# A change to a kernel

A Trainium2 kernel in raw Bass for eight cores. Each change is traced through the code before it is run; then its result is given, and at the end why.

## The inputs

From the reference program:

~~~python
kernel_name = 'mk_adj_preln_d4_adj_r2_ec4d1a'
~~~

The reference program's inputs, by name, type and shape, before any split over the cores:

~~~text
x: float32 [8, 1024, 128]
adj: int32 [8, 1024, 1024]
nodemask: float32 [8, 1024]
L0_gnn_weight: float32 [3, 128, 128]
L0_gnn_w_ih: float32 [384, 128]
L0_gnn_w_hh: float32 [384, 128]
L0_gnn_b_ih: float32 [384]
L0_gnn_b_hh: float32 [384]
L1_gnn_Wq: float32 [128, 128]
L1_gnn_Wk: float32 [128, 128]
L1_gnn_Wv: float32 [128, 128]
L1_gnn_Wo: float32 [128, 128]
L1_gnn_bo: float32 [128]
L2_gnn_W: float32 [128, 128]
L2_gnn_a: float32 [256, 1]
L3_gnn_W: float32 [128, 128]
L3_gnn_a: float32 [256, 1]
~~~

## The kernel

This version passes the check below. Parts that the changes do not touch are left out, as marked.

~~~python
from contextlib import ExitStack
from itertools import zip_longest
import concourse.bass as bass
from concourse import mybir
F32, BF16, F16, I32 = mybir.dt.float32, mybir.dt.bfloat16, mybir.dt.float16, mybir.dt.int32
ACT = mybir.ActivationFunctionType
ALU = mybir.AluOpType
P = 128
G, N, D = 8, 1024, 128
T = N // P
HALF = N // 2
TH = T // 2
LAYERS = 3
HEADS, HD = 8, 16
PAIRS = HEADS // 2
SLOT = 32
PARTS = 3
Q_BLOCKS = (0, 0, 1)
K_BLOCKS = (1, 0, 0)
ROWS = HD * len(Q_BLOCKS)
TOPS = 2
GROUP = P // 2
REST = HD * 2 * (PAIRS - 1)
TOP_UNIT = 64.0
LOW_TOP = -float(2 ** 21)
UNITS = 2 * PAIRS
ROW_BANKS, SCORE_BANKS = 3, 4
LAG = T // 2
UNIT_STEPS = T * PAIRS + LAG
AHEAD = 6
SLOPE = 0.2
EPS = 1e-5
NO_EDGE = -float(2 ** 100)
LOWEST = -3.0e38
LOW_F2 = -float(2 ** 70)
YBUFS, GBUFS = 8, 4
STEPS = 2 * T
RELUS_AHEAD = 4
TOP_AT = 5
NORM_FIRST = 3
WARM_START, WARM_SCORES, WARM_NORM, WARM_HALF = 21, 6, 20, 10
WARM_MAXIMA, WARM_ROWS = (7, 5), 4
WEXT = D + 3
PER_BANK = 3
STAGES = T
H_SCALE = float(2 ** 12)
PROBS = 16
OW = 132
GRU_COLS = {"ident": P, "wih_t": 3 * D, "w0_t": LAYERS * D, "whh_t": 3 * D, "bih": 3, "bhh": 3}
LATE_COLS = {"gat_wt": 2 * D, "gat_a": 4, "gat_arep": 4 * P, "wq": P + REST, "wk": P + REST, "wv": D, "wo": D,
             "wo_last": 2 * D, "bo": D, "slot_sum": P, "row_parts": 3}
def columns_of(tile, widths):
    at = 0
    for width in widths.values():
        yield tile[:, at:at + width]
        at += width
def build(nc, x, adj, adj_t, nodemask, gru_pack, late_pack, gat_w, out):
    with ExitStack() as ctx:
        def sb(name, shape, dt=F32):
            return ctx.enter_context(nc.sbuf_tensor(name, shape, dt))
        def sem(name):
            return ctx.enter_context(nc.semaphore(name))
        gru_s = sb("gru_s", [P, sum(GRU_COLS.values())])
        late_s = sb("late_s", [P, sum(LATE_COLS.values())])
        ident_s, wih_s, w0t_s, whh_s, bih_s, bhh_s = columns_of(gru_s, GRU_COLS)
        w0t_s = w0t_s.rearrange("p (l d) -> p l d", l=LAYERS)
        gwt_s, ga_s, garep_s, wq_s, wk_s, wv_s, wo_s, wo_last_s, bo_s, slotsum_s, rowparts_s = columns_of(late_s, LATE_COLS)
        gwt_s = gwt_s.rearrange("p (k d) -> p k d", k=2)
        ga_s = ga_s.rearrange("p (k c) -> p k c", k=2)
        garep_s = garep_s.rearrange("p (k c n) -> p k c n", k=2, c=2)
        wo_last_s = wo_last_s.rearrange("p (b d) -> p b d", b=2)
        brz_s = sb("brz_s", [P, 3])
        nbz_s = sb("nbz_s", [P, 1])
        gw_s = sb("gw_s", [P, 2, WEXT])
        warep_s = sb("warep_s", [P, 2, 2, P])
        identb_s = sb("identb_s", [P, P], BF16)
        minus_s = sb("minus_s", [PARTS, P], BF16)
        alone_col = sb("alone_col", [P, T], BF16)
        alone_row = sb("alone_row", [1, N], BF16)
        top_parts = sb("top_parts", [P, T, PARTS], BF16)
        top_row = sb("top_row", [PARTS, N], BF16)
        mask_s = sb("mask_s", [P, T])
        ones_s = sb("ones_s", [P, P])
        identh_s = sb("identh_s", [P, P], F16)
        minus_ident = sb("minus_ident", [P, P], F16)
        minus_lows = sb("minus_lows", [P, P], F16)
        ones_b = sb("ones_b", [P, PARTS], BF16)
        all_but_one = sb("all_but_one", [PARTS, 1])
        lone = sb("lone", [PARTS, N], BF16)
        top_units = sb("top_units", [TOPS, N], F16)
        rowsq = sb("rowsq", [P, 2])
        bound = sb("bound", [P, 2])
        grow = sb("grow", [P, 2])
        product = sb("product", [P, 1])
        shrink = sb("shrink", [P, 1])
        hsum = sb("hsum", [P, 2])
        vsum = sb("vsum", [1, HEADS, HD])
        vrest = sb("vrest", [1, HEADS, HD])
        vparts = sb("vparts", [1, PARTS, HEADS, SLOT], BF16)
        vsum_rows = sb("vsum_rows", [PARTS, HEADS, SLOT], BF16)
        edge01 = sb("edge01", [P, T, N], F16)
        noedge = sb("noedge", [P, T, N], BF16)
# ... lines 103 to 114 left out
        work = sb("work", [P, PROBS, HALF])
        q_rows = sb("q_rows", [P, PAIRS, N], F16)
        k_rows = sb("k_rows", [P, PAIRS, N], F16)
        qp = sb("qp", [P, 2, N], F16)
        kp = sb("kp", [P, 2, N], F16)
        vp = sb("vp", [P, T, HEADS, SLOT])
        rowmax = sb("rowmax", [P, 2, PAIRS, 2 * T])
        maxrest = sb("maxrest", [P, 2, 2 * TH])
        maxpart = sb("maxpart", [P, 2, 2 * TOPS * TH], F16)
# ... lines 124 to 134 left out
        psum = ctx.enter_context(nc.psum_tensor("banks", [P, 8, HALF], F32))
        halves = (slice(0, HALF), slice(HALF, N))
        quarters = (slice(0, HALF // 2), slice(HALF // 2, HALF))
        def two_banks(k):
            return psum[:, k:k + 2, :].rearrange("p a b -> p (a b)")
# ... lines 140 to 145 left out
        ctx_all = xn[:, :, :].rearrange("p t d -> p (t d)")
        squares = q_rows[:, PAIRS - 1, 0:4 * (P + REST)].bitcast(F32).rearrange("p (k c) -> p k c", k=2)
        f1row = qp[:, :, :].rearrange("p a n -> p (a n)").bitcast(F32)
        qmask_s, kmask_s, kunit_s = (rowparts_s[:, i:i + 1] for i in range(3))
# ... lines 150 to 154 left out
        WH_BANKS = len(wh_banks[0])
        f1_bank, f2_bank = (4, 7), (5, 6)
        last_sums, spread = 7, (4, 5, 6, 7)
        def score_bank(u):
            return (4, 7)[u % 2] if u < T else (4, 7, 5, 6)[u % 4]
        def sums(k, half):
            b = (bank_b, bank_a)[half][k][0]
            return psum[:, b:b + 2, 0:2 * OW].rearrange("p b (t c) -> p b t c", c=OW)
        gru_in, late_in = sem("gru_in"), sem("late_in")
        consts_ready, filled_s, folded, wfold_psum, wfold_ready = (
            sem(n) for n in ("consts_ready", "filled", "folded", "wfold_psum", "wfold_ready"))
        CONSTS, FILLS = 6, 14
        edge_ready, noedge_t_ready = sem("edge_ready"), sem("noedge_t_ready")
        x_in, stored = sem("x_in"), sem("stored")
        names = ("chain var_ready rstd_ready norm_ready turned hT_ready "
                 "hs_ready hnat_ready hi_ready lo_ready agg_ready aggT_ready hn_ready r_ready "
                 "n_ready z_ready rT_ready zT_ready wT_ready t_ready nT_ready h_ready back_ready "
                 "rowsq_ready sumsq_psum sumsq_saved bounded grow_ready product_ready shrink_ready weights_grown units_in "
                 "first_ready first_hi_ready rows0_ready proj_ready part1_ready rest_ready part2_ready rows_in maxpart_ready maxrow_ready rowmax_done "
                 "later_low later_rows hsum_ready crossed_in lone_psum lone_ready vsum_psum vsum_saved vsum_cut vsum_in "
                 "slot_ready slot_free v_psum v_ready score_ready prob_ready pv_done pair_saved "
                 "wh_psum wh_ready f2_ready f1_psum f1_ready fcol_saved alone_ready alone_psum alone_saved "
                 "small less_one top_ready top_psum toprow_ready gscore_ready relu_ready arg_ready gprob_ready "
                 "gpv_step gout_ready elu_out result_ready mask_in divided ctx_in rcp_ready spread_ready last_divided wo_ready gfold_ready").split()
        S = {n: sem(n) for n in names}
        stage_in = [sem(f"stage_in{k}") for k in range(STAGES)]
        stage_used = [sem(f"stage_used{k}") for k in range(STAGES)]
        max_in = [sem(f"max_in{u}") for u in range(UNITS)]
        def row_uses(unit):
            hp, half = divmod(unit, 2)
            return [("row", unit, hp, half * TH + i, a, h) for i in range(TH) for a in range(2) for h in range(2)]
        lead_uses = row_uses(0) + [("max", 0)] + row_uses(1)[:AHEAD]
        step_uses = row_uses(1)[AHEAD:]
        for unit in range(2, UNITS):
            rows = row_uses(unit)
            step_uses += rows[:2] + [("max", unit - 1)] + rows[2:]
        step_uses += [("max", UNITS - 1)] + [("sum", hp) for hp in range(PAIRS - 1)]
        slot_order = lead_uses + step_uses + [("sum", PAIRS - 1), ("wo",)]
        slot_at = {u: n for n, u in enumerate(slot_order)}
        def slot_bank(n):
            return n % ROW_BANKS
        def score_at(n):
            return ROW_BANKS + n % SCORE_BANKS
        def streams(step):
            at = [(half, *divmod(step - half * LAG, T)) for half in range(2)]
            return [(half, hp, kt) for half, hp, kt in at if step >= half * LAG and hp < PAIRS]
        jobs = [(step, half, hp, kt, a) for step in range(UNIT_STEPS) for a in (0, 1) for half, hp, kt in streams(step)]
        first_job = [sum(1 for j in jobs if j[0] < step) for step in range(UNIT_STEPS + 1)]
        def unit_ends(step):
            return [2 * hp + half for half, hp, kt in streams(step) if kt == T - 1]
        FIRST_ROWS = ((0, 0, 0), (1, 0, 2), (1, 1, 1))
        LATER_ROWS = 4
        rest_bank = ((3, 7), (5, 6))
        block = ctx.enter_context(nc.Block())
        gru_loads = [(gru_s[:], gru_pack)]
        late_loads = [(late_s[:], late_pack), (gw_s[:, :, 0:D], gat_w)]
        ROW_LOADS = 2 * (len(Q_BLOCKS) + len(K_BLOCKS))
        def rows_of(eng, keys, part):
            blocks, src, dst = ((Q_BLOCKS, qp, q_rows), (K_BLOCKS, kp, k_rows))[keys]
            eng.wait_ge(S[("part1_ready", "part2_ready")[part]], 2 * (keys + 1))
            for n, p in enumerate(blocks):
                if p == part:
                    for a in range(2):
                        eng.dma_start(dst[a * GROUP + n * HD:a * GROUP + (n + 1) * HD, 1:PAIRS, :],
                                      src[a * REST // 2:(a + 1) * REST // 2, part, :]).then_inc(S["rows_in"], 16)
        @block.sync
        def _(sp):
# ... lines 222 to 238 left out
            for a in range(2):
                for hp in range(1, PAIRS):
                    sp.dma_start(k_rows[a * GROUP + ROWS:a * GROUP + ROWS + TOPS, hp, :], top_units[:, :]).then_inc(S["units_in"], 16)
            def contexts(hp):
                sp.wait_ge(S["divided"], hp + 1)
                for j in range(4):
                    row = (2 * hp + j % 2) * HD
                    sp.dma_start(ctx_all[row:row + HD, halves[j // 2]], ctxn[SLOT * j:SLOT * j + HD, hp, :]).then_inc(S["ctx_in"], 16)
            def maxima_in(unit):
                hp, half = divmod(unit, 2)
                sp.wait_ge(S["maxrow_ready"], unit + 1)
                for a in range(2):
                    row = a * GROUP + ROWS
                    sp.dma_start(q_rows[row:row + TOPS, hp, halves[half]],
                                 maxrow[a * TOPS * TH:(a + 1) * TOPS * TH, unit % 2, :]).then_inc(max_in[unit], 16)
            for p in range(2):
                for keys in range(2):
# ... lines 256 to 258 left out
            sp.dma_start(vsum_rows[:, :, :], vparts[:, :, :, :]).then_inc(S["vsum_in"], 16)
            for unit in range(1, UNITS):
                maxima_in(unit)
            for hp in range(PAIRS - 1):
                contexts(hp)
            for h in range(2):
# ... lines 265 to 271 left out
            def deviations(*hs):
                for h in hs:
                    c = slice(h * TH, (h + 1) * TH)
                    norms[0] += 1
                    pool.wait_ge(S["var_ready"], norms[0])
                    pool.tensor_tensor(rstd[:, c], var[:, c], minus_half[:, c], ALU.pow).then_inc(S["rstd_ready"], 1)
# ... lines 278 to 324 left out
        def _(dve):
            v = nc.vector
            links = [0]
            def link(ins):
                links[0] += 1
                ins.then_inc(S["chain"], 1)
                dve.wait_ge(S["chain"], links[0])
            def chain():
                at = [0]
                def mark(ins):
                    links[0] += 1
                    ins.then_inc(S["chain"], 1)
                    at[0] = links[0]
                def before():
                    dve.wait_ge(S["chain"], at[0])
                return mark, before
            norms = [0]
            def normalise_steps(h, summed=False):
                ts = range(h * TH, (h + 1) * TH)
                c = slice(h * TH, (h + 1) * TH)
                mark, before = chain()
                if not summed:
                    for t in ts:
                        last = v.bn_stats(stats[:, t, :], xs[:, t, :])
                    mark(last)
                    yield
                    before()
                for t in ts:
                    last = v.bn_aggr(mv[:, t, :], stats[:, t, :])
                mark(last)
# ... lines 355 to 360 left out
                dve.wait_ge(S["rstd_ready"], n)
                for t in ts:
                    v.tensor_scalar(xn[:, t, :], xs[:, t, :], mv[:, t, 0:1], rstd[:, t:t + 1],
                                    ALU.subtract, ALU.mult).then_inc(S["norm_ready"], 1)
            def normalise(*hs, summed=False):
                for _ in zip_longest(*(normalise_steps(h, summed) for h in hs)):
                    pass
            def flat(tiles, h):
                return tiles[:, h * TH:(h + 1) * TH, :].rearrange("p t d -> p (t d)")
            dve.wait_ge(x_in, 16)
            normalise(0, 1)
            for h in range(2):
                dve.wait_ge(S["norm_ready"], TH * (h + 1))
                v.tensor_scalar(hs[:, halves[h]], flat(xn, h), 0.0, H_SCALE, ALU.max, ALU.mult).then_inc(S["hs_ready"], 1)
            dve.wait_ge(gru_in, 16 * len(gru_loads))
            v.tensor_tensor(brz_s[:], bih_s[:], bhh_s[:], ALU.add).then_inc(consts_ready, 1)
            dve.wait_ge(consts_ready, 1)
            v.tensor_scalar(nbz_s[:], brz_s[:, 1:2], -1.0, None, ALU.mult).then_inc(consts_ready, 1)
            for t in range(T):
                dve.wait_ge(stage_in[t], 16)
                v.tensor_scalar(edge01[:, t, :], stage[:, t, :], 0.0, None, ALU.not_equal).then_inc(edge_ready, 1)
                if t == 0:
                    for h in range(2):
                        dve.wait_ge(S["hi_ready"], h + 1)
                        v.tensor_tensor(h_lo[:, halves[h]], hs[:, halves[h]], h_hi[:, halves[h]], ALU.subtract
                                        ).then_inc(S["lo_ready"], 1)
            def no_edges(*ts):
                for t in ts:
                    v.tensor_scalar(noedge[:, t, :], stage[:, t, :], 0.0, NO_EDGE, ALU.is_le, ALU.mult
                                    ).then_inc(stage_used[t], 1)
# ... lines 391 to 394 left out
            for l in range(LAYERS):
# ... lines 396 to 401 left out
                if l == 1:
                    no_edges(*range(4, T))
                    dve.wait_ge(late_in, 16 * len(late_loads))
                    for keys in range(2):
                        v.tensor_tensor_reduce(squares[:, keys, :], w_rows[keys], w_rows[keys], 1.0, 0.0, ALU.mult, ALU.add,
# ... lines 407 to 430 left out
            for t in range(T):
                dve.wait_ge(stage_used[t], 1)
            def empty(use):
                n, kind = slot_at[use], use[0]
                bank = slot_bank(n)
                dve.wait_ge(S["slot_ready"], n + 1)
                if kind == "row":
                    _, unit, hp, t, a, h = use
                    if n >= 2:
                        dve.wait_ge(S["slot_free"], n - 1)
                    v.tensor_tensor_reduce(junk[:, n % 2, 0:HALF], psum[:, bank, :], noedge[:, t, halves[h]], 1.0, LOWEST,
                                           ALU.add, ALU.max, rowmax[:, h, hp, a * T + t:a * T + t + 1]
                                           ).then_inc(S["slot_free"], 1)
                elif kind == "max":
                    unit = use[1]
                    if unit >= 2:
                        dve.wait_ge(max_in[unit - 2], 16 * 2)
                    v.tensor_copy(maxrow[:, unit % 2, :], psum[0:2 * TOPS * TH, bank, :].bitcast(F16)[:, 0:P]
                                  ).then_inc(S["slot_free"], 1)
                    dve.wait_ge(S["slot_free"], n + 1)
                    dve.sem_inc(S["maxrow_ready"], 1)
                elif kind == "sum":
                    hp = use[1]
                    if hp:
                        dve.wait_ge(S["slot_free"], slot_at[("sum", hp - 1)] + 1)
                    link(v.reciprocal(rl[:], psum[:, bank, :]))
                    v.tensor_tensor(ctxn[:, hp, :], pvs[:, hp, :], rl[:], ALU.mult).then_inc(S["slot_free"], 1)
                    dve.wait_ge(S["slot_free"], n + 1)
                    dve.sem_inc(S["divided"], 1)
            def last_contexts():
                n = slot_at[("sum", PAIRS - 1)]
                hp = PAIRS - 1
                dve.wait_ge(S["slot_ready"], n + 1)
                link(v.reciprocal(rcp[:], psum[:, last_sums, 0:4 * TH]))
                v.tensor_copy(rl[:].rearrange("p (c r) -> p c r", r=SLOT), rcp[:, :, None].to_broadcast([P, 4 * TH, SLOT])
                              ).then_inc(S["rcp_ready"], 1)
                def divide(i):
                    c = slice(i * P, (i + 1) * P)
                    dve.wait_ge(S["spread_ready"], i + 1)
                    v.tensor_tensor(ctxn[:, hp, c], pvs[:, hp, c], psum[:, spread[i], 0:P], ALU.mult).then_inc(S["last_divided"], 1)
                def add(i):
                    dve.wait_ge(S["wo_ready"], i + 1)
                    x_i = xs[:, i:T:TH, :]
                    link(v.tensor_tensor(x_i, psum[:, i, 0:2 * P].rearrange("p (h d) -> p h d", h=2), x_i, ALU.add))
                    for t in (i, i + TH):
                        last = v.bn_stats(stats[:, t, :], xs[:, t, :])
                    return last
# ... lines 478 to 481 left out
                link(last)
            def cut_maxima(unit):
                hp, half = divmod(unit, 2)
                tops = [rowmax[:, h, hp, :].rearrange("p (a t) -> p a t", a=2)[:, :, half * TH:(half + 1) * TH] for h in range(2)]
                rest = maxrest[:, unit % 2, :].rearrange("p (a t) -> p a t", a=2)
                parts = maxpart[:, unit % 2, :].rearrange("p (a c t) -> p a c t", a=2, c=TOPS)
                dve.wait_ge(S["slot_free"], slot_at[("row", unit, hp, half * TH + TH - 1, 1, 1)] + 1)
                link(v.scalar_tensor_tensor(out=rest, in0=tops[0], scalar=LOW_TOP, in1=tops[1], op0=ALU.max, op1=ALU.max))
                link(v.tensor_scalar(parts[:, :, 0, :], rest, 1.0 / TOP_UNIT, None, ALU.mult))
                v.scalar_tensor_tensor(out=parts[:, :, 1, :], in0=parts[:, :, 0, :], scalar=-TOP_UNIT, in1=rest,
                                       op0=ALU.mult, op1=ALU.add).then_inc(S["maxpart_ready"], 1)
            dve.wait_ge(noedge_t_ready, T)
            for use in slot_order[:-2]:
                if use == ("max", 0):
                    cut_maxima(0)
                    dve.wait_ge(S["product_ready"], 1)
                    v.reciprocal(shrink[:], product[:]).then_inc(S["shrink_ready"], 1)
                empty(use)
                if use[0] == "row" and use[1] >= 1 and use[3:] == ((use[1] % 2) * TH + TH - 1, 1, 1):
                    cut_maxima(use[1])
            dve.wait_ge(S["slot_free"], slot_at[("row", 1, 0, T - 1, 1, 1)] + 1)
            link(v.tensor_tensor(gm[:], rowmax[:, 0, 0, 0:T], rowmax[:, 1, 0, 0:T], ALU.max))
            v.tensor_scalar(alone_col[:], gm[:], NO_EDGE / 2, NO_EDGE, ALU.is_lt, ALU.mult).then_inc(S["alone_ready"], 1)
            dve.wait_ge(late_in, 16 * len(late_loads))
            link(v.tensor_tensor(xs[:, :, :], xs[:, :, :], bo_s[:, None, :].to_broadcast([P, T, D]), ALU.add))
            last_contexts()
            normalise(0, 1, summed=True)
            for k in range(2):
                def row_maxima(t):
                    v.tensor_tensor_reduce(junk[:, t % 2, :], two_banks(f2_bank[0]), noedge[:, t, :], 1.0, LOW_F2,
                                           ALU.add, ALU.max, mf2[:, t:t + 1]).then_inc(S["rowmax_done"], 1)
# ... lines 513 to 526 left out
                def exponent(u):
                    dve.wait_ge(S["gscore_ready"], k * STEPS + u + 1)
                    dve.wait_ge(S["relu_ready"], k * STEPS + u + 1)
                    y = gy[:, u % YBUFS, :]
                    v.scalar_tensor_tensor(out=y, in0=psum[:, score_bank(u), :], scalar=fcol[:, u % T, 2:3], in1=y,
                                           op0=ALU.add, op1=ALU.add).then_inc(S["arg_ready"], 1)
# ... lines 533 to 598 left out
        def _(act):
            a = nc.scalar
            def turn_in(k, banks=(0, 1), hs=(0, 1)):
                for h in hs:
                    act.wait_ge(S["turned"], 2 * k + h + 1)
                    a.activation(hT[:, h * HALF:(h + 1) * HALF], psum[:, banks[h], :], ACT.Relu).then_inc(S["hT_ready"], 1)
# ... lines 605 to 612 left out
            for l in range(LAYERS):
# ... lines 614 to 617 left out
                for h in range(2):
# ... lines 619 to 624 left out
                    a.activation(zT[:, c], psum[:, 6 + h, :], ACT.Sigmoid, bias=brz_s[:, 1:2]).then_inc(S["zT_ready"], 1)
                    a.activation(wT[:, c], psum[:, 6 + h, :], ACT.Sigmoid, bias=nbz_s[:], scale=-1.0).then_inc(S["wT_ready"], 1)
                    act.wait_ge(S["t_ready"], 2 * l + h + 1)
                    a.activation(nT[:, c], tT[:, c], ACT.Tanh, bias=bih_s[:, 2:3]).then_inc(S["nT_ready"], 1)
# ... lines 629 to 647 left out
            def part(keys, h, p):
                out = (qp, kp)[keys][0:REST, p, halves[h]]
                act.wait_ge(S[("proj_ready", "rest_ready")[p]], 2 * keys + h + 1)
                a.copy(out, psum[0:REST, rest_bank[keys][h], :]).then_inc(S[("part1_ready", "part2_ready")[p]], 1)
            act.wait_ge(noedge_t_ready, T)
            for i, (keys, h, bank) in enumerate(FIRST_ROWS):
                act.wait_ge(S["first_ready"], i + 1)
                if keys:
                    a.activation(first_hi[:, i, :], psum[:, bank, :], ACT.Identity, bias=kunit_s).then_inc(S["first_hi_ready"], 1)
                else:
                    a.copy(first_hi[:, i, :], psum[:, bank, :]).then_inc(S["first_hi_ready"], 1)
            act.wait_ge(S["v_psum"], 2)
            a.copy(vp[:, :, :, 0:HD], two_banks(5).rearrange("p (t h d) -> p t h d", t=T, h=HEADS)).then_inc(S["v_ready"], 1)
            n = len(FIRST_ROWS)
            act.wait_ge(S["first_ready"], n + 1)
            a.copy(first_hi[:, n, :], psum[:, LATER_ROWS, :]).then_inc(S["first_hi_ready"], 1)
            part(0, 0, 0)
            act.wait_ge(S["later_low"], 1)
            a.copy(q_rows[:, 0, halves[1]], psum[:, LATER_ROWS, :]).then_inc(S["later_rows"], 1)
            part(0, 1, 0)
            for h in range(2):
                part(1, h, 0)
            for h in range(2):
                a.activation(workn[:, h, 0:HALF], hT[:, halves[h]], ACT.Copy, accum_out=hsum[:, h:h + 1]).then_inc(S["hsum_ready"], 1)
            for keys in range(2):
                for h in range(2):
                    part(keys, h, 1)
            act.wait_ge(S["vsum_psum"], 1)
            a.copy(vsum[:], psum[0:1, LATER_ROWS, 0:D].rearrange("p (h d) -> p h d", h=HEADS)).then_inc(S["vsum_saved"], 1)
            def save(unit):
                hp, half = divmod(unit, 2)
                rows = slice(half * GROUP, (half + 1) * GROUP)
                act.wait_ge(S["pv_done"], hp * T + half * LAG + T)
                a.copy(pvs[rows, hp, :], psum[rows, 7, :]).then_inc(S["pair_saved"], 1)
            act.wait_ge(S["shrink_ready"], 1)
            for n, (step, half, hp, kt, _) in enumerate(jobs):
                act.wait_ge(S["score_ready"], n + 1)
                if n >= PROBS:
                    act.wait_ge(S["pv_done"], jobs[n - PROBS][0] + 1)
                a.activation(work[:, n % PROBS, :], psum[:, score_at(n), :], ACT.Exp, scale=shrink[:]).then_inc(S["prob_ready"], 1)
                if step >= 2 and n == first_job[step] + 1:
                    for unit in unit_ends(step - 2):
                        save(unit)
            save(UNITS - 1)
            act.wait_ge(S["alone_psum"], 1)
            a.copy(alone_row[:], psum[0:1, 7, :].bitcast(BF16)).then_inc(S["alone_saved"], 1)
            for k in range(2):
                turn_in(2 + k, bank_a[k], (0, 1) if k == 0 else (1,))
                def projected(b):
                    tiles = slice(b * PER_BANK, min((b + 1) * PER_BANK, T))
                    n = tiles.stop - tiles.start
                    return tiles, psum[:, wh_banks[k][b], 0:n * WEXT].rearrange("p (t c) -> p t c", c=WEXT)
                def columns(b):
                    act.wait_ge(S["wh_psum"], WH_BANKS * k + b + 1)
                    tiles, o = projected(b)
                    a.copy(fcol[:, tiles, :], o[:, :, D:WEXT]).then_inc(S["fcol_saved"], 1)
                def states(b):
                    tiles, o = projected(b)
                    a.copy(wh[:, tiles, 0:D], o[:, :, 0:D]).then_inc(S["wh_ready"], 1)
                for h in range(2):
                    act.wait_ge(S["f1_psum"], 2 * k + h + 1)
                    a.copy(f1row[:, halves[h]], psum[:, f1_bank[h], :]).then_inc(S["f1_ready"], 1)
                def relu(u):
                    if u >= YBUFS:
                        act.wait_ge(S["gprob_ready"], k * STEPS + u - YBUFS + 1)
                    a.activation(gy[:, u % YBUFS, :], f1row[:, halves[u // T]], ACT.Relu, bias=fcol[:, u % T, 1:2]
                                 ).then_inc(S["relu_ready"], 1)
                def top_rows(half):
                    act.wait_ge(S["top_psum"], 2 * k + half + 1)
                    a.copy(top_row[:, halves[half]], psum[0:PARTS, bank_a[k][1], :].bitcast(BF16)[:, 0:HALF]
                           ).then_inc(S["toprow_ready"], 1)
                columns(0)
# ... lines 720 to 732 left out
                for u in range(STEPS):
                    act.wait_ge(S["arg_ready"], k * STEPS + u + 1)
                    if u >= GBUFS:
                        act.wait_ge(S["gpv_step"], k * STEPS + u - GBUFS + 1)
                    a.activation(gp[:, u % GBUFS, :], gy[:, u % YBUFS, :], ACT.Exp).then_inc(S["gprob_ready"], 1)
                    if u == TOP_AT:
                        top_rows(1)
                    if u + RELUS_AHEAD < STEPS:
                        relu(u + RELUS_AHEAD)
                    if k == 0 and u == T + 5:
                        act.wait_ge(S["gout_ready"], 1)
                        a.activation(gexp[:, 0, :], gup[:, 0, :], ACT.Exp).then_inc(S["elu_out"], 1)
                if k == 0:
                    turn_in(3, bank_a[1], (0,))
                    act.wait_ge(S["gout_ready"], 2)
                    a.activation(gexp[:, 1, :], gup[:, 1, :], ACT.Exp).then_inc(S["elu_out"], 1)
        @block.tensor
        def _(pe):
            mm = nc.tensor.matmul
            def keep_warm(n, bank, source=edge01[:, 0, :]):
                for _ in range(n):
                    mm(psum[:, bank, :], source[:, 0:P], source[:, 0:HALF], start=True, stop=True)
            def turn_out(k, banks=(0, 1), hs=(0, 1)):
                for h in hs:
                    for t in range(TH):
                        pe.wait_ge(S["norm_ready"], k * T + h * TH + t + 1)
                        last = nc.tensor.transpose(psum[:, banks[h], t * P:(t + 1) * P], xn[:, h * TH + t, :], ident_s[:])
                    last.then_inc(S["turned"], 1)
            pe.wait_ge(filled_s, 1)
            keep_warm(WARM_START, 2, qp[:, 0, :])
            pe.wait_ge(gru_in, 16 * len(gru_loads))
            for l in range(LAYERS):
                last = mm(psum[:, 4 + l, 0:3 * D], w0t_s[:, l, :], wih_s[:], start=True, stop=True)
            last.then_inc(wfold_psum, 1)
            turn_out(0)
            def tiles_of(h):
                return range(h * TH, (h + 1) * TH)
            def natural(l, h):
                pe.wait_ge(S["h_ready"], 2 * (l - 1) + h + 1)
                for t in range(TH):
                    last = nc.tensor.transpose(psum[:, h, t * P:(t + 1) * P],
                                               hT[:, (h * TH + t) * P:(h * TH + t + 1) * P], ident_s[:])
                return last
            def state_gates(h):
                for gate in range(2):
                    mm(psum[:, 4 + 2 * gate + h, :], whh_s[:, gate * D:(gate + 1) * D], hT[:, halves[h]], start=True, stop=False)
            def aggregate(l, sources, targets):
                for m, ready in ((h_hi, "hi_ready"), (h_lo, "lo_ready")):
                    for s in sources:
                        pe.wait_ge(S[ready], 2 * l + s // TH + 1)
                        if l == 0:
                            pe.wait_ge(edge_ready, s + 1)
                        for h in targets:
                            last = mm(psum[:, 2 + h, :], m[:, s * P:(s + 1) * P], edge01[:, s, halves[h]],
                                      start=(m is h_hi and s == 0), stop=(m is h_lo and s == T - 1))
                return last
            def input_gates(l, h):
                c = halves[h]
                pe.wait_ge(S["lo_ready"], 2 * l + h + 1)
                mm(psum[:, h, :], whh_s[:, 2 * D:3 * D], hT[:, c], start=True, stop=True).then_inc(S["hn_ready"], 1)
                pe.wait_ge(S["aggT_ready"], 2 * l + h + 1)
                mm(psum[:, 4 + h, :], wfold_s[:, l, 0:D], aggT[:, c], start=False, stop=True).then_inc(S["r_ready"], 1)
                mm(psum[:, 2 + h, :], wfold_s[:, l, 2 * D:3 * D], aggT[:, c], start=True, stop=True).then_inc(S["n_ready"], 1)
                mm(psum[:, 6 + h, :], wfold_s[:, l, D:2 * D], aggT[:, c], start=False, stop=True).then_inc(S["z_ready"], 1)
# ... lines 797 to 819 left out
            def lone_rows(h):
                for t in range(T):
                    pe.wait_ge(noedge_t_ready, t + 1)
                    last = mm(psum[0:PARTS, 5 - h, :], ones_b[:], noedge_t[:, t, halves[h]], start=(t == 0), stop=(t == T - 1))
                last.then_inc(S["lone_psum"], 1)
# ... lines 825 to 827 left out
            natural(LAYERS, 1).then_inc(S["back_ready"], 1)
            pe.wait_ge(late_in, 16 * len(late_loads))
            for k in range(2):
                mm(psum[:, 6 + k, 0:2 * P], gwt_s[:, k, :], garep_s[:, k, :, :].rearrange("p c n -> p (c n)"), start=True, stop=True)
                last = mm(psum[:, 6 + k, 2 * P:2 * P + 2], gwt_s[:, k, :], ga_s[:, k, :], start=True, stop=True)
            last.then_inc(folded, 1)
            pe.wait_ge(S["sumsq_saved"], 1)
            lone_rows(1)
            turn_out(1)
            def slots_free(n):
                before = [m for m in range(n) if slot_bank(m) == slot_bank(n)]
                if before:
                    pe.wait_ge(S["slot_free"], before[-1] + 1)
            def row_product(use):
                _, unit, hp, t, a, h = use
                rows = slice(a * GROUP, a * GROUP + ROWS)
                return mm(psum[:, slot_bank(slot_at[use]), :], q_rows[rows, hp, t * P:(t + 1) * P],
                          k_rows[rows, hp, halves[h]], start=True, stop=True)
            def fill(use):
                n, kind = slot_at[use], use[0]
                bank = slot_bank(n)
                slots_free(n)
                if kind == "row":
                    last = row_product(use)
                elif kind == "max":
                    pe.wait_ge(S["maxpart_ready"], use[1] + 1)
                    last = nc.tensor.transpose(psum[0:2 * TOPS * TH, bank, :].bitcast(F16)[:, 0:P],
                                               maxpart[:, use[1] % 2, :], identh_s[:])
                elif kind == "sum":
                    pe.wait_ge(S["pair_saved"], 2 * use[1] + 2)
                    last = mm(psum[:, bank, :], slotsum_s[:], pvs[:, use[1], :], start=True, stop=True)
                last.then_inc(S["slot_ready"], 1)
            def project():
                rows = (PAIRS - 1) * 2 * HD
                pe.wait_ge(S["slot_free"], slot_at[("sum", PAIRS - 2)] + 1)
                pe.wait_ge(S["ctx_in"], 16 * 4 * (PAIRS - 1))
                pe.wait_ge(S["prob_ready"], len(jobs) - 3)
                for t in range(T):
                    mm(psum[:, t % TH, t // TH * P:(t // TH + 1) * P], ctx_all[0:rows, t * P:(t + 1) * P], wo_s[0:rows, :],
                       start=(t < TH), stop=False, skip_group_check=True)
            def project_last():
                hp = PAIRS - 1
                pe.wait_ge(S["pair_saved"], UNITS)
                for i in range(TH):
                    last = mm(psum[:, last_sums, 4 * i:4 * (i + 1)], pvs[:, hp, i * P:(i + 1) * P], slotsum_s[:, 0:P:SLOT],
                              start=True, stop=True)
                last.then_inc(S["slot_ready"], 1)
                pe.wait_ge(S["rcp_ready"], 1)
                for i in range(TH):
                    mm(psum[:, spread[i], 0:P], rl[:, i * P:(i + 1) * P], ident_s[:],
                       start=True, stop=True).then_inc(S["spread_ready"], 1)
                for i in range(TH):
                    pe.wait_ge(S["last_divided"], i + 1)
                    for h in range(2):
                        last = mm(psum[:, i, h * P:(h + 1) * P], ctxn[:, hp, i * P:(i + 1) * P], wo_last_s[:, h, :],
                                  start=False, stop=True, skip_group_check=True)
                    last.then_inc(S["wo_ready"], 1)
            def values(h):
                for t in range(TH):
                    last = mm(psum[:, 5 + h, t * P:(t + 1) * P], hT[:, (h * TH + t) * P:(h * TH + t + 1) * P],
                              wv_s[:], start=True, stop=True)
                last.then_inc(S["v_psum"], 1)
            def mask(n):
                _, half, hp, kt, a = jobs[n]
                if n >= SCORE_BANKS:
                    pe.wait_ge(S["prob_ready"], n - SCORE_BANKS + 1)
                for r in range(2):
                    rows, cols = slice(r * GROUP, (r + 1) * GROUP), slice((r ^ half) * GROUP, ((r ^ half) + 1) * GROUP)
                    edges = (noedge_t[rows, kt, halves[0]], crossed[rows, kt, :])[half]
                    mm(psum[cols, score_at(n), :], identb_s[rows, rows], edges, start=True, stop=False, skip_group_check=True)
            def score(n):
                _, half, hp, kt, a = jobs[n]
                rows = slice(a * GROUP, a * GROUP + ROWS + TOPS)
                mm(psum[:, score_at(n), :], k_rows[rows, hp, kt * P:(kt + 1) * P], q_rows[rows, hp, halves[half]],
                   start=False, stop=True, skip_group_check=True).then_inc(S["score_ready"], 1)
            def context(step):
                pe.wait_ge(S["prob_ready"], first_job[step + 1])
                if step == 0:
                    pe.wait_ge(S["vsum_in"], 16)
                ns = range(first_job[step], first_job[step + 1])
                for n in ns:
                    _, half, hp, kt, a = jobs[n]
                    if kt == 0:
                        if hp:
                            pe.wait_ge(S["pair_saved"], 2 * hp + half - 1)
                        j = 2 * half + a
                        mm(psum[SLOT * j:SLOT * (j + 1), 7, :], vsum_rows[:, 2 * hp + a, :], lone[:, halves[half]],
                           start=True, stop=False, skip_group_check=True)
                for n in ns:
                    _, half, hp, kt, a = jobs[n]
                    j = 2 * half + a
                    last = mm(psum[SLOT * j:SLOT * (j + 1), 7, :], vp[:, kt, 2 * hp + a, :], work[:, n % PROBS, :],
                              start=False, stop=(kt == T - 1), skip_group_check=True)
                last.then_inc(S["pv_done"], 1)
# ... lines 922 to 929 left out
            pe.wait_ge(consts_ready, CONSTS)
            def later_rows():
                mm(psum[:, LATER_ROWS, :], w_rows[0][:, 0:P], hT[:, halves[1]], start=True, stop=False, skip_group_check=True
                   ).then_inc(S["first_ready"], 1)
            def later_low():
                n = len(FIRST_ROWS)
                pe.wait_ge(S["first_hi_ready"], n + 1)
                mm(psum[:, LATER_ROWS, :], minus_lows[:], first_hi[:, n, :], start=False, stop=True, skip_group_check=True
                   ).then_inc(S["later_low"], 1)
            def project_rest(keys, h):
                if keys:
                    pe.wait_ge(S["v_ready"], 1)
                mm(psum[0:REST, rest_bank[keys][h], :], w_rows[keys][:, P:P + REST], hT[:, halves[h]], start=True, stop=False,
                   skip_group_check=True).then_inc(S["proj_ready"], 1)
            def rest_low(keys):
                for h in range(2):
                    pe.wait_ge(S["part1_ready"], 2 * keys + h + 1)
                    mm(psum[0:REST, rest_bank[keys][h], :], minus_ident[0:REST, 0:REST], (qp, kp)[keys][0:REST, 0, halves[h]],
                       start=False, stop=True, skip_group_check=True).then_inc(S["rest_ready"], 1)
            def value_sums():
                pe.wait_ge(S["later_rows"], 1)
                pe.wait_ge(S["hsum_ready"], 2)
                for h in range(2):
                    last = mm(psum[0:1, LATER_ROWS, 0:D], hsum[:, h:h + 1], wv_s[:], start=(h == 0), stop=(h == 1))
                last.then_inc(S["vsum_psum"], 1)
            rows = iter(lead_uses)
            def next_rows(n):
                for _ in range(n):
                    fill(next(rows))
            pe.wait_ge(S["rows0_ready"], len(FIRST_ROWS))
            next_rows(2)
            later_rows()
            next_rows(2)
            project_rest(0, 0)
            next_rows(2)
            later_low()
            project_rest(0, 1)
            next_rows(2)
            project_rest(1, 0)
            next_rows(2)
            project_rest(1, 1)
            next_rows(2)
            rest_low(0)
            next_rows(2)
            rest_low(1)
            next_rows(3)
            value_sums()
            next_rows(AHEAD)
            pe.wait_ge(S["vsum_saved"], 1)
            keep_warm(WARM_SCORES, 7)
            todo = list(step_uses)
            for step in range(UNIT_STEPS):
                for half, hp, kt in streams(step):
                    if kt == 0 and half and not hp:
                        pe.wait_ge(S["crossed_in"], 16 * 2)
                    if kt == 0:
                        pe.wait_ge(max_in[2 * hp + half], 16 * 2)
                ns = list(range(first_job[step], first_job[step + 1]))
                for turn in range(2):
                    rows = []
                    while todo and len(rows) < 2:
                        if todo[0][0] == "sum" and step < T * todo[0][1] + LAG + T + 2:
                            break
                        use = todo.pop(0)
                        if use[0] == "row":
                            rows.append(use)
                        else:
                            fill(use)
                            if use[0] == "sum":
                                break
                    a = 1 - rows[0][4] if rows else turn
                    now = [n for n in ns if jobs[n][4] == a]
                    if not todo and len(ns) == 2:
                        now = ns if turn == 0 else []
                    if rows and rows[0] == row_uses(2)[0]:
                        pe.wait_ge(S["rows_in"], 16 * ROW_LOADS)
                        pe.wait_ge(S["units_in"], 16 * 2 * (PAIRS - 1))
                    for n in now:
                        mask(n)
                    for i in range(2):
                        if i < len(rows):
                            slots_free(slot_at[rows[i]])
                            row_product(rows[i]).then_inc(S["slot_ready"], 1)
                        if i < len(now):
                            score(now[i])
                    if step and turn:
                        context(step - 1)
                if step == UNIT_STEPS - 1:
                    project()
            context(UNIT_STEPS - 1)
            project_last()
            pe.wait_ge(S["alone_ready"], 1)
            for t in range(T):
                last = nc.tensor.transpose(psum[0:1, 7, :].bitcast(BF16)[:, t * P:(t + 1) * P], alone_col[:, t:t + 1], identb_s[:])
            last.then_inc(S["alone_psum"], 1)
            keep_warm(WARM_NORM, 4)
            for k in range(2):
                a_banks = bank_a[k]
                def less_rows(bank, rows):
                    return mm(psum[:, bank, :], minus_s[0:rows.shape[0], :], rows, start=False, stop=True, skip_group_check=True)
                def columns_of(f, bank, h):
                    return mm(psum[:, bank, :], warep_s[:, k, f, :], hT[:, halves[h]], start=True, stop=(f == 1), skip_group_check=True)
                def f2_of(h):
                    pe.wait_ge(S["hT_ready"], 2 * (2 + k) + h + 1)
                    columns_of(1, f2_bank[h], h).then_inc(S["f2_ready"], 1)
                def f1_of(h):
                    pe.wait_ge(S["alone_saved"], 1)
                    columns_of(0, f1_bank[h], h)
                    less_rows(f1_bank[h], alone_row[:, halves[h]]).then_inc(S["f1_psum"], 1)
                if k == 0:
                    turn_out(2 + k, a_banks)
                    for h in range(2):
                        f2_of(h)
                    for h in range(2):
                        f1_of(h)
                else:
                    pe.wait_ge(S["arg_ready"], k * STEPS)
                    turn_out(2 + k, a_banks, (0,))
                    f2_of(0)
                    f1_of(0)
                    keep_warm(WARM_HALF, f1_bank[1])
                    turn_out(2 + k, a_banks, (1,))
                    f2_of(1)
# ... lines 1053 to 1075 left out
                def continue_rows():
                    pe.wait_ge(S["wh_ready"], WH_BANKS * (k + 1))
                    keep_warm(WARM_ROWS, wh_banks[k][2])
                def top_rows(half):
                    pe.wait_ge(S["top_ready"], 2 * k + half + 1)
                    for i in range(TH):
                        last = nc.tensor.transpose(psum[0:PARTS, a_banks[1], :].bitcast(BF16)[:, i * P:(i + 1) * P],
                                                   top_parts[:, half * TH + i, :], identb_s[:])
                    last.then_inc(S["top_psum"], 1)
                keep_warm(WARM_MAXIMA[0], score_bank(0))
                pe.wait_ge(S["rowmax_done"], k * T + TH)
                keep_warm(WARM_MAXIMA[1], score_bank(0))
                top_rows(0)
                for u in range(2):
                    gat_scores(u)
                issued = 2
                for u in range(STEPS):
# ... lines 1093 to 1100 left out
                    for i in range(TH):
                        last = mm(o[:, i // 2, i % 2, 0:D + 1], gp[:, u % GBUFS, i * P:(i + 1) * P], wh[:, t, 0:D + 1],
                                  start=(t == 0 and i % 2 == 0), stop=(t == T - 1), skip_group_check=True)
                    last.then_inc(S["gpv_step"], 1)
def kernel(x, adj, nodemask, L0_gnn_weight, L0_gnn_w_ih, L0_gnn_w_hh, L0_gnn_b_ih, L0_gnn_b_hh,
# ... lines 1106 to 1109 left out
    def by_row(w):
        pairs = w.reshape(D, PAIRS, 2, HD)
        first = np.zeros((D, 2, GROUP), w.dtype)
        first[:, :, :ROWS] = np.tile(pairs[:, 0], (1, 1, ROWS // HD))
        rest = pairs[:, 1:].transpose(0, 2, 3, 1)
        return np.concatenate([first.reshape(D, P), rest.reshape(D, REST)], axis=1)
    def row_parts():
        o = np.zeros((2, GROUP, 3), f32)
        for i, blocks in enumerate((Q_BLOCKS, K_BLOCKS)):
            for n, p in enumerate(blocks):
                o[:, n * HD:(n + 1) * HD, i] = -p
        o[:, ROWS:ROWS + TOPS, 1] = 1
        o[:, ROWS:ROWS + TOPS, 2] = -TOP_UNIT, -1
        return o.reshape(P, 3)
    def last_rows(w):
        o = np.zeros((2, 2, 2, SLOT, D), w.dtype)
        for b in range(2):
            o[b, b, :, :HD] = w.reshape(PAIRS, 2, HD, D)[PAIRS - 1]
        return o.reshape(2, P, D).transpose(1, 0, 2)
    f32 = np.float32
# ... lines 1130 to 1142 left out
    def side_by_side(parts, widths):
        return np.concatenate([parts[name].reshape(P, width) for name, width in widths.items()], axis=1)
# ... lines 1145 to 1153 left out
    for name, a in arrays.items():
        for core in range(G):
            feeds[core]["in_" + name] = np.ascontiguousarray(a[core] if name in per_graph else a)
        shape = feeds[0]["in_" + name].shape
        args.append(nc.dram_tensor("in_" + name, shape, mybir.dt.from_np(a.dtype), kind="ExternalInput").ap())
    out = nc.dram_tensor("out", (P, T, D), F32, kind="ExternalOutput").ap()
    build(nc, *args, out)
    results = run(nc, feeds, core_ids=list(range(G))).results
    return np.stack([r["out"].transpose(1, 0, 2).reshape(N, D) for r in results])
~~~

## The check

Each version is built for the chip and then run in the instruction-level simulator with its race detector on. The run must end, and the outputs must be finite and agree with the reference within bounds. A version can fail by a data race, a semaphore race, a deadlock, NaN or inf, wrong values, a read of memory that it has not written, or a refusal by the build. The simulator fills memory that was never written with NaN and refuses most reads of bytes that still belong to an earlier tile.

## Change 1, to the kernel above

~~~diff
--- before.py
+++ after.py
@@ -38,7 +38,7 @@
 RELUS_AHEAD = 4
 TOP_AT = 5
 NORM_FIRST = 3
-WARM_START, WARM_SCORES, WARM_NORM, WARM_HALF = 21, 6, 20, 10
+WARM_START, WARM_TOPS, WARM_SCORES, WARM_NORM, WARM_HALF = 21, 8, 6, 20, 10
 WARM_MAXIMA, WARM_ROWS = (7, 5), 4
 WEXT = D + 3
 PER_BANK = 3
@@ -70,6 +70,7 @@
         garep_s = garep_s.rearrange("p (k c n) -> p k c n", k=2, c=2)
         wo_last_s = wo_last_s.rearrange("p (b d) -> p b d", b=2)
         brz_s = sb("brz_s", [P, 3])
+        exp_first = sb("exp_first", [P, 1])
         nbz_s = sb("nbz_s", [P, 1])
         gw_s = sb("gw_s", [P, 2, WEXT])
         warep_s = sb("warep_s", [P, 2, 2, P])
@@ -188,6 +189,7 @@
         for unit in range(2, UNITS):
             rows = row_uses(unit)
             step_uses += rows[:2] + [("max", unit - 1)] + rows[2:]
+        last_max = len(step_uses)
         step_uses += [("max", UNITS - 1)] + [("sum", hp) for hp in range(PAIRS - 1)]
         slot_order = lead_uses + step_uses + [("sum", PAIRS - 1), ("wo",)]
         slot_at = {u: n for n, u in enumerate(slot_order)}
@@ -679,15 +681,16 @@
                 rows = slice(half * GROUP, (half + 1) * GROUP)
                 act.wait_ge(S["pv_done"], hp * T + half * LAG + T)
                 a.copy(pvs[rows, hp, :], psum[rows, 7, :]).then_inc(S["pair_saved"], 1)
+            a.activation(exp_first[:], nbz_s[:], ACT.Exp)
             act.wait_ge(S["shrink_ready"], 1)
             for n, (step, half, hp, kt, _) in enumerate(jobs):
+                if step >= 2 and n == first_job[step]:
+                    for unit in unit_ends(step - 2):
+                        save(unit)
                 act.wait_ge(S["score_ready"], n + 1)
                 if n >= PROBS:
                     act.wait_ge(S["pv_done"], jobs[n - PROBS][0] + 1)
                 a.activation(work[:, n % PROBS, :], psum[:, score_at(n), :], ACT.Exp, scale=shrink[:]).then_inc(S["prob_ready"], 1)
-                if step >= 2 and n == first_job[step] + 1:
-                    for unit in unit_ends(step - 2):
-                        save(unit)
             save(UNITS - 1)
             act.wait_ge(S["alone_psum"], 1)
             a.copy(alone_row[:], psum[0:1, 7, :].bitcast(BF16)).then_inc(S["alone_saved"], 1)
@@ -857,25 +860,29 @@
                     pe.wait_ge(S["pair_saved"], 2 * use[1] + 2)
                     last = mm(psum[:, bank, :], slotsum_s[:], pvs[:, use[1], :], start=True, stop=True)
                 last.then_inc(S["slot_ready"], 1)
-            def project():
+            def project(*ts):
                 rows = (PAIRS - 1) * 2 * HD
-                pe.wait_ge(S["slot_free"], slot_at[("sum", PAIRS - 2)] + 1)
-                pe.wait_ge(S["ctx_in"], 16 * 4 * (PAIRS - 1))
-                pe.wait_ge(S["prob_ready"], len(jobs) - 3)
-                for t in range(T):
+                if ts[0] == 0:
+                    pe.wait_ge(S["slot_free"], slot_at[("sum", PAIRS - 2)] + 1)
+                    pe.wait_ge(S["ctx_in"], 16 * 4 * (PAIRS - 1))
+                    pe.wait_ge(S["prob_ready"], len(jobs))
+                for t in ts:
                     mm(psum[:, t % TH, t // TH * P:(t // TH + 1) * P], ctx_all[0:rows, t * P:(t + 1) * P], wo_s[0:rows, :],
                        start=(t < TH), stop=False, skip_group_check=True)
             def project_last():
                 hp = PAIRS - 1
+                project(0, 1, 2)
                 pe.wait_ge(S["pair_saved"], UNITS)
                 for i in range(TH):
                     last = mm(psum[:, last_sums, 4 * i:4 * (i + 1)], pvs[:, hp, i * P:(i + 1) * P], slotsum_s[:, 0:P:SLOT],
                               start=True, stop=True)
                 last.then_inc(S["slot_ready"], 1)
+                project(3, 4, 5)
                 pe.wait_ge(S["rcp_ready"], 1)
                 for i in range(TH):
                     mm(psum[:, spread[i], 0:P], rl[:, i * P:(i + 1) * P], ident_s[:],
                        start=True, stop=True).then_inc(S["spread_ready"], 1)
+                project(6, 7)
                 for i in range(TH):
                     pe.wait_ge(S["last_divided"], i + 1)
                     for h in range(2):
@@ -972,12 +979,14 @@
             rest_low(0)
             next_rows(2)
             rest_low(1)
-            next_rows(3)
+            next_rows(2)
+            keep_warm(WARM_TOPS, 7)
+            next_rows(1)
             value_sums()
             next_rows(AHEAD)
             pe.wait_ge(S["vsum_saved"], 1)
             keep_warm(WARM_SCORES, 7)
-            todo = list(step_uses)
+            todo = step_uses[:last_max] + [("turn",)] + step_uses[last_max:]
             for step in range(UNIT_STEPS):
                 for half, hp, kt in streams(step):
                     if kt == 0 and half and not hp:
@@ -991,6 +1000,8 @@
                         if todo[0][0] == "sum" and step < T * todo[0][1] + LAG + T + 2:
                             break
                         use = todo.pop(0)
+                        if use[0] == "turn":
+                            break
                         if use[0] == "row":
                             rows.append(use)
                         else:
@@ -1014,8 +1025,6 @@
                             score(now[i])
                     if step and turn:
                         context(step - 1)
-                if step == UNIT_STEPS - 1:
-                    project()
             context(UNIT_STEPS - 1)
             project_last()
             pe.wait_ge(S["alone_ready"], 1)
~~~

### Trace

1. Hunks in the diff's order.
- `WARM_TOPS` = 8 is a new constant.
- `exp_first` is a new SBUF tile, [P, 1] F32, 4 bytes per partition.
- `last_max = len(step_uses)` marks an index; `slot_order` and `slot_at` are unchanged.
- ACT gains `a.activation(exp_first[:], nbz_s[:], ACT.Exp)`, and `save(unit)` moves ahead of the first job of a step (bank 7, `pvs`, `pair_saved`, `pv_done`).
- `project` becomes `project(*ts)`: called in three pieces from `project_last`, its `prob_ready` wait rises to `len(jobs)`, and the old call is removed (banks 0-3).
- `next_rows(3)` is split, with `keep_warm(WARM_TOPS, 7)` between the pieces (bank 7).
- `todo` gains a `("turn",)` marker, which ends a turn.

2. `exp_first`. ACT reads `nbz_s`, written by DVE with the second `consts_ready` increment. ACT already used it as `bias=nbz_s[:]` for `wT` in every layer, before this point on the same queue. That earlier read passes the check, so its ordering covers this one. Nothing reads `exp_first`. Both operands are SBUF F32, which is legal for ScalarE.

3. Moved `save`. Units end at steps 7, 11, 15, 19, 23, 27, 31 and 35. All but the last are saved at step end+2: 9, 13, 17, 21, 25, 29, 33. The question is whether ACT can block PE by waiting before its first job of the step. For unit 0, `pv_done >= 0*8 + 0 + 8 = 8`. That increment comes from `context(7)`, issued in turn 1 of step 8, needing `prob_ready >= first_job[8]`. ACT at `first_job[9]` has already issued every job of steps 0-8, so `context(7)` does not need the blocked one. For unit 6 the wait is 32, met by `context(31)` in step 32, while ACT stands at step 33. PE may wait on `prob_ready` of later jobs, but only after that context on its own queue. No cycle forms.

4. Bank 7 during `save`. The copy reads partitions of one `half` (quadrants 0-1 or 2-3). The next pair's start in that half waits `pair_saved >= 2*hp + half - 1`: for hp 1, half 0 that is 1, exactly unit 0's save. The other half lies in different quadrants, which the Trainium skill's PSUM page says may be accessed at the same time.

5. `("turn",)`. Step rows number 10 + 6*16 = 106, two per turn, hence 53 turns, numbered 0 to 52. Turn 53 (step 26, turn 1) pops the marker and breaks with `rows` empty, so `a = turn = 1`. Turn 52 took the pair with a = 1, so its jobs had a = 0; both job halves of step 26 are issued once. Turn 54 (step 27, turn 0) fills `("max", 7)` and then `("sum", 0)`. Step 28 waits `max_in[7]`, after that fill. `("sum", 2)` waits for step 30, where `pair_saved >= 6` follows from unit 5's save at step 29. The slots are still filled in `slot_order`.

6. `project`. Its pieces use banks `t % TH`. Banks 0-2 are covered by `slot_free` of the last "sum" slot, since DVE empties slots in order. Bank 3 is a score bank, and `prob_ready >= len(jobs)` precedes t = 3 on the PE queue. Tiles 0-3 carry `start`, and 4-7 write other columns with cleared bits, so they overwrite. The final `wo_last_s` matmuls come after `project(6, 7)`. The removed call dropped no wait; its three waits sit under `ts[0] == 0`.

7. `keep_warm(WARM_TOPS, 7)`. It issues eight matmuls with `start=True` onto `psum[:, 7, :]`, all 128 partitions by 512 columns, and contains no wait. Who else uses bank 7 then? `rest_bank = ((3, 7), (5, 6))`, so keys 0, h 1 is bank 7. PE writes it in `project_rest(0, 1)`, then adds the low part in `rest_low(0)` and increments `rest_ready`. ACT reads it in `part(0, 1, 1)`: `a.copy(out, psum[0:REST, rest_bank[keys][h], :])` with REST = 96, after `rest_ready >= 2`.

8. Is that ACT read ordered before the warm matmuls? ACT's order is `part(0,0,0)`, `later_low` copy, `part(0,1,0)`, `part(1,0,0)`, `part(1,1,0)`, two `accum_out` activations, `part(0,0,1)`, `part(0,1,1)`. The last wait PE makes on ACT before the warm matmuls is in `rest_low(1)`: `part1_ready >= 4`, met by `part(1,1,0)`. Three ACT instructions lie between that point and the read of bank 7. No `part2_ready` wait stands on PE there.

9. Could the rows close it through DVE? The next_rows counts are seven twos (14 rows), then rows 14 and 15 before the warm matmuls. Their `slots_free` waits name slots 11 and 12 (banks 2 and 0), so `slot_free` 12 and 13. DVE's `empty` for rows waits only on `slot_ready` and `slot_free`; `product_ready` is met only at `("max", 0)`, which is filled after the warm matmuls. No chain leads from ACT's `part(0,1,1)` to PE.

10. The older `keep_warm(WARM_SCORES, 7)` was safe because `pe.wait_ge(S["vsum_saved"], 1)` precedes it, and ACT's `vsum` copy follows all four part-2 copies. The new call lies before that wait. PE therefore writes bank 7, quadrants 0-2, with nothing ordering it against ACT's read of the same quadrants. The same page of the skill names a TensorE write against a ScalarE read in one bank and quadrant as a collision. If PE goes first, the second part of q's low half is also replaced by edge products.

11. Weighing. The moved saves, the marker and the split `project` close. The unordered write to bank 7 is present on every schedule, since no semaphore path exists; wrong values would be only its consequence. The forecast is a data race on PSUM bank 7 between the new warm matmuls and `part(0, 1, 1)`.

Verdict before the run: it fails with a data race (chance of passing: 4 in 100).

### Result

The version failed with a data race.

~~~text
PsumBankConflict: PSUM bank conflict (core 0): PE WRITE(banks) and the earlier Activation READ(banks) both use PSUM bank 7, partitions 0-31, and nothing orders them: the earlier instruction is Activation instruction #70 and engine PE is only synchronized with Activation instructions through #66.
Prior Instruction I-1386 : ACT TensorCopy wait:S[rest_ready]>=2 out=[dt.float16@qp_set+1536:[[2048, 96], [1, 512]]] in=[dt.float32@banks_set+3584:[[4096, 96], [1, 512]]]  update:S[part2_ready]++1
Current Instruction I-2398 :  PE Matmult out=[dt.float32@banks_set+3584:[[4096, 128], [1, 512]]] in=[dt.float16@edge01_set:[[8192, 128], [1, 512]], dt.float16@edge01_set:[[8192, 128], [1, 128]]] start_tensor_calc=True stop_tensor_calc=True tile_size=(128, 128) tile_position=(0, 0) 
~~~

## Trying a fix

Steps 7 to 10 found this fault: I-2398 is the `keep_warm(WARM_TOPS, 7)` write, and I-1386, Activation #70, is the `rest_ready` >= 2 copy of `part(0, 1, 1)`; #66 is `part(1, 1, 0)`. PE needs `part2_ready` >= 2 before warming, which keeps both bank and position.

~~~diff
--- before.py
+++ after.py
@@ -981,4 +981,5 @@
             rest_low(1)
             next_rows(2)
+            pe.wait_ge(S["part2_ready"], 2)
             keep_warm(WARM_TOPS, 7)
             next_rows(1)
~~~

The second `part2_ready` increment belongs to the bank 7 copy itself, so the warm writes follow it. The new risk is a deadlock: ACT needs `proj_ready` up to 4 and `rest_ready` 2 to get there, and PE has issued those matmuls before the wait, so no cycle forms. The moved saves, the marker and the split `project` did not run as far as this stop shows, and a fault there could still be hidden; traced again, they close. Chance of passing: 90 in 100.

The patched version passed the check.

The pass confirms that `part2_ready` >= 2 orders the `part(0, 1, 1)` copy before the warm matmuls, and that this wait brings no deadlock in the simulator; the patched version was not run on a chip. The patch cures the fault. It gives up any overlap of these eight matmuls with ACT's two `accum_out` activations and first two part-2 copies. The moved saves, the marker and the split `project` passed together; none was tested alone.

## Why change 1 failed

The deciding rule, on the Trainium skill's PSUM page, is that two engines may not use one bank and quadrant unordered. Before the change, the first PE write to bank 7 after `rest_low(0)` was `keep_warm(WARM_SCORES, 7)`, behind `vsum_saved`. By that page a TensorE write meeting a ScalarE read raises error 1004 and spoils data, so a chip is at risk whenever the two overlap. If PE wrote first, q data would be lost (not run).

The trace in hindsight. The forecast was right, and steps 7 to 9 decided it.

Step 10 has a slip: "the second part of q's low half". `part(0, 1, 1)` fills `halves[1]`, columns 512 to 1023, the upper half. Step 6 has another: the wait names `("sum", PAIRS - 2)`, which is not the last "sum" slot, since `("sum", PAIRS - 1)` follows it; that one uses bank 7, so banks 0 to 2 are still covered.

The result confirms step 9: no indirect path through DVE orders that read. The failing run does not test the moved saves, the marker or the split `project`. The repair touches none of them, and the patched version passed with all three in place.

To carry over. When filler matmuls are added to a PSUM bank, list the last read or write of that bank by each other engine in the quadrants written, and find the PE wait that covers that very access; a wait on an earlier instruction of that engine's queue does not.
